# A change to a kernel

A Trainium2 kernel in Tile for eight cores. Each change is traced through the code before it is run; then its result is given, and at the end why.

## The inputs

From the reference program:

~~~python
kernel_name = 'mk_seq_postln_d1_jaxref_r8_859f54'
~~~

The reference program's inputs, by name, type and shape, before any split over the cores:

~~~text
L0_attn_x: bfloat16 [1, 2048, 128]
L0_attn_Wqkv: bfloat16 [1536, 128]
L0_attn_Wo: bfloat16 [128, 512]
L0_ffn_ln_g: bfloat16 [128]
L0_ffn_ln_b: bfloat16 [128]
L0_ffn_aw1: bfloat16 [128, 512]
L0_ffn_ab1: bfloat16 [512]
L0_ffn_aw2: bfloat16 [512, 128]
L0_ffn_ab2: bfloat16 [128]
L0_ffn_gate_w: bfloat16 [128, 6]
L0_ffn_gate_b: bfloat16 [6]
L0_ffn_ew1: bfloat16 [6, 128, 256]
L0_ffn_eb1: bfloat16 [6, 256]
L0_ffn_ew2: bfloat16 [6, 256, 128]
L0_ffn_eb2: bfloat16 [6, 128]
L0_ffn_gens: bfloat16 [4, 128, 128]
L0_ffn_gc_w: bfloat16 [256, 1]
L0_ffn_gc_b: bfloat16 [1]
~~~

## The kernel

This version passes the check below.

~~~python
import numpy as np
import ml_dtypes
from concourse import mybir
import concourse.bass as bass
from concourse.masks import make_identity
BF = mybir.dt.bfloat16
F32 = mybir.dt.float32
F32R = mybir.dt.float32r
I32 = mybir.dt.int32
U32 = mybir.dt.uint32
AF = mybir.ActivationFunctionType
OP = mybir.AluOpType
AX = mybir.AxisListType
ET = mybir.EngineType
T = 2048
D = 128
HD = 64
NEG = -1.0e30
EPS = 1e-5
SAFE = 70.0
LIM = 16.0 * SAFE
EPS2 = EPS * EPS / (1.0 + EPS)
KX = float(np.sqrt(128.0 / (1.0 + EPS)))
K1 = float(np.sqrt(128.0))
B_H = 0
B_AB = 2048
B_EX = 2200
B_EPS = 2976
B_G = 2980
B_W = 3008
CW = 648
def input_shard_spec():
    return {
        "L0_attn_Wqkv": (("core_a", "core_b", "hbm"), None),
        "L0_ffn_gens": (("core_a", "core_b"), None, None),
    }
def _tables():
    bf = ml_dtypes.bfloat16
    pos = np.arange(T, dtype=np.float32)[:, None]
    div = np.exp(np.arange(0, HD, 2, dtype=np.float32) * np.float32(-np.log(10000.0) / HD)).astype(np.float32)
    ang = (pos * div).astype(np.float32)
    pe = np.stack([np.sin(ang), np.cos(ang)], axis=-1).reshape(T, HD)
    pet = np.concatenate([pe.T, pe.T], axis=0)
    c = np.zeros((128, CW), np.float32)
    c[:, 0:128] = np.eye(128)
    s = np.arange(128)[:, None]
    t = np.arange(128)[None, :]
    c[:, 128:256] = np.where(t < s, 0.0, 1.0)
    c[:, 256:384] = np.eye(128) - 1.0 / 128.0
    c[:, 384:512] = np.where(t < s, NEG, 0.0)
    c[:64, 512:576] = 1.0
    c[64:, 576:640] = 1.0
    c[:, 640:648] = np.arange(8)[None, :]
    return np.concatenate([c, pet], axis=1).astype(bf)
def kernel(tc, ins, outs):
    nc = tc.nc
    P = 128
    x = ins["L0_attn_x"]
    out = outs[0]
    tab_d = nc.inline_tensor(_tables(), name="tab")
    pid = nc.sync.partition_id()
    groups = [list(range(8))]
    V = nc.vector
    stt = nc.vector.scalar_tensor_tensor
    mm = nc.tensor.matmul
    with (
        tc.sbuf_pool(name="sb", bufs=1) as sb,
        tc.sbuf_pool(name="wk", bufs=2) as wk,
        tc.sbuf_pool(name="pp", bufs=12) as ppool,
        tc.psum_pool(name="psS", bufs=2) as psS,
        tc.psum_pool(name="psO", bufs=2) as psO,
        tc.psum_pool(name="psM", bufs=2) as psM,
    ):
        with tc.manual_schedule(engines={ET.PE, ET.DVE, ET.Activation, ET.SP, ET.Pool}):
            wT = sb.tile([P, 320], BF, name="wT")
            xT = sb.tile([P, T], BF, name="xT")
            cst = sb.tile([P, CW + T], BF, name="cst")
            pet = cst[:, CW : CW + T]
            wq = sb.tile([96, 2, P], BF, name="wq")
            nc.sync.dma_start_transpose(out=xT[:, 0:512], in_=x[0, 0:512, :])
            nc.scalar.dma_start(out=wq[:], in_=ins["L0_attn_Wqkv"][:, :].rearrange("(n p) e -> p n e", p=96))
            nc.scalar.dma_start(out=pet[:, 0:512], in_=tab_d[:, CW : CW + 512])
            nc.sync.dma_start_transpose(out=xT[:, 512:1024], in_=x[0, 512:1024, :])
            nc.scalar.dma_start(out=pet[:, 512:1024], in_=tab_d[:, CW + 512 : CW + 1024])
            nc.sync.dma_start_transpose(out=xT[:, 1024:2048], in_=x[0, 1024:2048, :])
            nc.sync.dma_start(out=cst[:, 0:CW], in_=tab_d[:, 0:CW])
            nc.sync.dma_start(out=pet[:, 1024:2048], in_=tab_d[:, CW + 1024 : CW + 2048])
            nc.scalar.preload_act_table_set("exp_and_others")
            idt = sb.tile([P, P], BF, name="idt")
            make_identity(nc, idt[:])
            ident = idt[:]
            bz = sb.tile([P, B_W], BF, name="bz")
            nc.gpsimd.memset(bz[:], 0.0)
            nc.gpsimd.memset(bz[0:1, B_EPS : B_EPS + 1], float(np.sqrt(128.0 * EPS2)))
            nc.gpsimd.memset(bz[0:1, B_G : B_G + 8], NEG)
            spare = sb.tile([P, 12, 65], F32, name="spare")
            nc.gpsimd.memset(spare[:], 0.0)
            tri = cst[:, 128:256]
            cent = cst[:, 256:384]
            maskT = cst[:, 384:512]
            wz = sb.tile([P, 512], BF, name="wz")
            V.memset(wz[:], 0.0)
            selqk = sb.tile([P, P], BF, name="selqk")
            V.memset(selqk[:], 0.0)
            V.memset(selqk[0:64, 0:64], 1.0)
            V.memset(selqk[64:128, 64:128], 1.0)
            st_ = {}
            NSQ = 3
            def r32(name):
                return sb.tile([P, 256], F32R, name=name)
            gen = sb.tile([P, 256], BF, name="gen")
            nc.sync.dma_start(out=gen[:, 0:128], in_=ins["L0_ffn_gens"][0, :, :])
            nc.sync.dma_start_transpose(out=gen[:, 128:256], in_=ins["L0_ffn_gens"][0, :, :])
            B1 = r32("B1")
            nc.gpsimd.tensor_scalar(B1[:], gen[:], 1.0 / (1 << NSQ), None, OP.mult)
            idp = sb.tile([P, 256], F32, name="idp")
            nc.gpsimd.tensor_copy(idp[:, 0:128], ident)
            nc.gpsimd.tensor_copy(idp[:, 128:256], ident)
            BI = sb.tile([P, 256], F32, name="BI")
            nc.gpsimd.tensor_tensor(BI[:], B1[:], idp[:], OP.add)
            P1 = sb.tile([P, 256], F32, name="P1")
            nc.gpsimd.tensor_scalar(P1[:], B1[:], 0.25, None, OP.mult)
            nc.gpsimd.tensor_tensor(P1[:], P1[:], idp[:], OP.add)
            st_.update(B1=B1, BI=BI, P1=P1)
            a2T = sb.tile([P, 512], BF, name="a2T")
            nc.sync.dma_start_transpose(out=a2T[:], in_=ins["L0_ffn_aw2"][:, :])
            e2T = sb.tile([P, 1536], BF, name="e2T")
            e2v = ins["L0_ffn_ew2"][:, :, :].rearrange("e h d -> (e h) d")
            nc.sync.dma_start_transpose(out=e2T[:, 0:1024], in_=e2v[0:1024, :])
            nc.sync.dma_start_transpose(out=e2T[:, 1024:1536], in_=e2v[1024:1536, :])
            lsum = sb.tile([P, P], F32, name="lsum")
            V.memset(lsum[:], 0.0)
            V.memset(lsum[0:1, :], 1.0)
            V.memset(lsum[64:65, :], 1.0)
            ones = sb.tile([P, P], BF, name="ones")
            V.memset(ones[:], 1.0)
            va = sb.tile([P, 16, HD + 1], BF, name="va")
            V.memset(va[:, :, HD : HD + 1], 1.0)
            nhalf = sb.tile([P, 2], F32, name="nhalf")
            V.memset(nhalf[:], -0.5)
            u2 = [sb.tile([P, 129], F32, name=f"u2{h}") for h in range(2)]
            for h in range(2):
                nc.gpsimd.memset(u2[h][:, 128:129], float(np.sqrt(128.0 * EPS)))
            one1 = sb.tile([P, 1], F32, name="one1")
            V.memset(one1[:], 1.0)
            keep = sb.tile([P, 1], F32, name="keep")
            V.memset(keep[:], 1.0)
            pz = psM.tile([P, 512], F32, name="m")
            for _ in range(6):
                mm(pz[:], lhsT=wz[:, 0:128], rhs=wz[:], start=True, stop=True)
            pw = psS.tile([P, 2, 512], F32, name="s")[:, 0, :]
            for n in range(2):
                mm(pw[:, 96 * n : 96 * n + 96], lhsT=wq[:, n, :], rhs=ident[0:96, 0:96], start=True, stop=True)
            for _ in range(2):
                mm(pz[:], lhsT=wz[:, 0:128], rhs=wz[:], start=True, stop=True)
            V.tensor_copy(wT[:, 0:192], pw[:, 0:192])
            V.tensor_copy(wT[:, 192:256], wT[:, 64:128])
            V.tensor_copy(wT[:, 256:320], wT[:, 0:64])
            A = sb.tile([P, T], BF, name="A")
            B = sb.tile([P, T], BF, name="B")
            sq = sb.tile([P, T], BF, name="sq")
            nmx = sb.tile([P, 4], F32, name="nmx")
            run = sb.tile([P, 4], F32, name="run")
            sc = sb.tile([P, 3], F32, name="sc")
            flag = sb.tile([1, 1], I32, name="flag")
            pb_ = {}
            pa_ = {}
            def proj(c):
                cs = slice(512 * c, 512 * c + 512)
                a_ = psM.tile([P, 512], F32, name="m")[:]
                pa_[c] = a_
                mm(a_, lhsT=wT[:, 0:128], rhs=xT[:, cs], start=True, stop=False)
                mm(a_, lhsT=ident, rhs=pet[:, cs], start=False, stop=True)
            def projb(c):
                cs = slice(512 * c, 512 * c + 512)
                pb_[c] = psO.tile([P, 512], F32, name="o")
                mm(pb_[c][:], lhsT=wT[:, 192:320], rhs=xT[:, cs], start=True, stop=True)
            def aevac(c):
                cs = slice(512 * c, 512 * c + 512)
                if c < 2:
                    nc.scalar.activation(sq[:, cs], pa_[c], AF.Square)
                nc.scalar.activation(A[:, cs], pa_[c], AF.Identity)
            def badd(c):
                cs = slice(512 * c, 512 * c + 512)
                V.tensor_tensor(B[:, cs], pb_[c][:], pet[:, cs], OP.add)
            def swap(c):
                cs = slice(512 * c, 512 * c + 512)
                nc.sync.dma_start(out=B[0:64, cs], in_=A[64:128, cs])
                nc.sync.dma_start(out=B[64:128, cs], in_=A[0:64, cs])
            def square(c):
                cs = slice(512 * c, 512 * c + 512)
                V.tensor_tensor(sq[:, cs], A[:, cs], A[:, cs], OP.mult)
            pn_ = {}
            def bn(c):
                cs = slice(512 * c, 512 * c + 512)
                if c == 0:
                    pn = psS.tile([P, 2, 512], F32, name="s")[:, 0, :]
                else:
                    pn = psM.tile([P, 512], F32, name="m")[:]
                pn_[c] = pn
                mm(pn, lhsT=selqk[:], rhs=sq[:, cs], start=True, stop=True)
                V.tensor_reduce(nmx[:, c : c + 1], pn, AX.X, OP.max)
                if c > 0:
                    V.tensor_reduce(run[:, c : c + 1], nmx[:, 0 : c + 1], AX.X, OP.max)
            def bl(c):
                pn = pn_[c]
                src = nmx if c == 0 else run
                mm(pn[:, 0:1], lhsT=lsum[:], rhs=src[:, c : c + 1], start=True, stop=True)
                if c < 3:
                    V.tensor_scalar(sc[:, c : c + 1], pn[:, 0:1], LIM, 0.125, OP.is_le, OP.mult)
                else:
                    V.tensor_scalar(flag[:], pn[0:1, 0:1], LIM, None, OP.is_gt)
            pv_ = {}
            def v_mm(g):
                pv = psO.tile([P, 512], F32, name="o") if g == 0 else psM.tile([P, 512], F32, name="m")
                pv_[g] = pv
                for b in range(8):
                    bb = 8 * g + b
                    mm(pv[:, 64 * b : 64 * b + 64], lhsT=xT[:, 128 * bb : 128 * bb + 128], rhs=wT[:, 128:192], start=True, stop=True)
            def v_evac(g):
                src = pv_[g][:].rearrange("p (b d) -> p b d", d=64)
                dst = va[:, 8 * g : 8 * g + 8, 0:HD]
                V.tensor_copy(dst, src)
            an = [sb.tile([P, 8, HD], BF, name=f"an{h}") for h in range(2)]
            rcv = [sb.tile([P, 8, HD], BF, name=f"rcv{h}") for h in range(2)]
            def full(c):
                return [[(c, 2 * p, 0, 0), (c, 2 * p + 1, 0, 512)] for p in range(2 * c)]
            def diag(c):
                d = 4 * c
                return [(c, d, 0, 0), (c, d + 1, 1, 512), (c, d + 3, 3, 896)]
            po = {}
            stS = {}
            ptS = {}
            def qk(n_, piece):
                s_ = psS.tile([P, 2, 512], F32, name="s")
                sf = s_[:].rearrange("p a b -> p (a b)")
                for (c, sbk, off, pos) in piece:
                    n = 512 - 128 * off
                    h = pos // 512
                    k_ = (B if h == 0 else A)[64 * h : 64 * h + 64, 128 * sbk : 128 * sbk + 128]
                    q_ = (A if h == 0 else B)[64 * h : 64 * h + 64, 512 * c + 128 * off : 512 * c + 512]
                    mm(sf[:, pos : pos + n], lhsT=k_, rhs=q_, start=(pos % 512 == 0), stop=True, skip_group_check=True)
                for (c, sbk, off, pos) in piece:
                    if sbk >= 4 * c:
                        mm(sf[:, pos : pos + 128], lhsT=ident, rhs=maskT, start=False, stop=True, skip_group_check=True)
                stS[n_] = sf
            def ex(n_, piece, scale):
                tot = max(pos + 512 - 128 * off for (_, _, off, pos) in piece)
                pt = ppool.tile([P, 1024], BF, name="pt")
                nc.scalar.activation(pt[:, 0:tot], stS[n_][:, 0:tot], AF.Exp, scale=scale)
                ptS[n_] = pt
            def pv(n_, piece, chunk, last=False):
                first = chunk not in po
                if first:
                    po[chunk] = [psO.tile([P, 512], F32, name="o") for _ in range(2)]
                pt = ptS[n_]
                es = [e for e in piece if e[0] == chunk]
                for e in es:
                    (c, sbk, off, pos) = e
                    for tb in range(off, 4):
                        a = pos + 128 * (tb - off)
                        for h in range(2):
                            mm(
                                po[c][h][:, 65 * tb : 65 * tb + 65], lhsT=pt[64 * h : 64 * h + 64, a : a + 128],
                                rhs=va[64 * h : 64 * h + 64, sbk, :], start=first, stop=last and e is es[-1] and tb == 3, skip_group_check=True,
                            )
                        first = False
            def evac(c):
                p0, p1 = po[c]
                t1 = wk.tile([P, 260], F32, name="t1")
                if c < 1:
                    V.tensor_copy(t1[:], p1[:, 0:260])
                    V.tensor_tensor(t1[:], t1[:], p0[:, 0:260], OP.add)
                else:
                    stt(t1[:], p1[:, 0:260], keep[:], spare[:, 4 * c - 4 : 4 * c, :].rearrange("p a b -> p (a b)"), OP.mult, OP.add)
                    stt(t1[:], p0[:, 0:260], keep[:], t1[:], OP.mult, OP.add)
                yield
                tv = t1[:].rearrange("p (t d) -> p t d", d=65)
                rl = wk.tile([P, 4, 1], F32, name="rl")
                V.reciprocal(rl[:], tv[:, :, 64:65])
                V.tensor_tensor(an[c // 2][:, 4 * (c % 2) : 4 * (c % 2) + 4, :], tv[:, :, 0:64], rl[:].broadcast_to([P, 4, 64]), OP.mult)
            def exchange(h):
                with tc.collective(replica_groups=groups, shared_outs=[rcv[h][:]], sems=1) as cc:
                    (recv,) = cc.sems
                    cc.remote_dma_broadcast_einops(rcv[h][:], an[h][:], remote_sem=recv, rearrange="R p S f -> S p R f")
                    cc.wait_inc(recv, 16, acquire=[rcv[h][:]])
            lo, hi = slice(0, 128), slice(128, 256)
            def pair_mm(l0, r0, l1, r1):
                pe_ = psM.tile([P, 512], F32, name="m")
                mm(pe_[:, 0:128], lhsT=l0, rhs=r0, start=True, stop=True)
                mm(pe_[:, 128:256], lhsT=l1, rhs=r1, start=True, stop=True)
                return pe_[:, 0:256]
            def ex1():
                B1 = st_["B1"]
                B2 = r32("B2")
                V.tensor_copy(B2[:], pair_mm(B1[:, hi], B1[:, lo], B1[:, lo], B1[:, hi]))
                st_["B2"] = B2
            def ex2a():
                B1, B2, BI, P1 = st_["B1"], st_["B2"], st_["BI"], st_["P1"]
                B3 = r32("B3")
                V.tensor_copy(B3[:], pair_mm(B2[:, hi], B1[:, lo], B2[:, lo], B1[:, hi]))
                st_["B3"] = B3
            def ex2b():
                B2, B3, P1 = st_["B2"], st_["B3"], st_["P1"]
                Va = sb.tile([P, 256], F32, name="Va")
                stt(Va[:], B2[:], 1.0 / 20.0, P1[:], OP.mult, OP.add)
                Vt = r32("Vt")
                stt(Vt[:], B3[:], 1.0 / 120.0, Va[:], OP.mult, OP.add)
                st_["Vt"] = Vt
            def ex3():
                B2, BI = st_["B2"], st_["BI"]
                W = sb.tile([P, 256], F32, name="W")
                stt(W[:], B2[:], 0.5, BI[:], OP.mult, OP.add)
                st_["W"] = W
            def ex4():
                B3, Vt, W = st_["B3"], st_["Vt"], st_["W"]
                X = r32("X0")
                stt(X[:], pair_mm(B3[:, hi], Vt[:, lo], Vt[:, lo], B3[:, hi]), 1.0 / 6.0, W[:], OP.mult, OP.add)
                st_["X"] = X
            def exsq(i):
                X = st_["X"]
                X2 = r32(f"X{i}")
                V.tensor_copy(X2[:], pair_mm(X[:, hi], X[:, lo], X[:, lo], X[:, hi]))
                st_["X"] = X2
            it1 = [diag(0), [(0, 2, 2, 0)]] + full(1) + [diag(1), [(1, 6, 2, 0)]]
            it2 = full(2) + [diag(2), [(2, 10, 2, 0), (3, 14, 2, 256)]] + full(3) + [diag(3)]
            c1_ = [0, 0, 1, 1, 1, 1]
            def qk1(k):
                qk((1, k), it1[k])
            def ex1_(k):
                ex((1, k), it1[k], sc[:, c1_[k] : c1_[k] + 1])
            def pv1(k):
                pv((1, k), it1[k], c1_[k], last=k in (1, 5))
            def qk2(k):
                qk((2, k), it2[k])
            def ex2_(k):
                ex((2, k), it2[k], sc[:, 2:3] if k < 4 else 0.125)
            def pv2(k, c=None):
                c = (2 if k < 6 else 3) if c is None else c
                pv((2, k), it2[k], c, last=(k == 5 and c == 2) or k == 12)
            proj(0)
            aevac(0)
            projb(0)
            badd(0)
            proj(1)
            aevac(1)
            bn(0)
            projb(1)
            qk1(0)
            bl(0)
            badd(1)
            proj(2)
            ex1_(0)
            aevac(2)
            swap(2)
            bn(1)
            qk1(1)
            v_mm(0)
            ex1_(1)
            qk1(2)
            bl(1)
            ex1_(2)
            proj(3)
            aevac(3)
            swap(3)
            square(2)
            v_evac(0)
            qk1(3)
            ex1_(3)
            bn(2)
            pv1(0)
            square(3)
            qk1(4)
            ex1_(4)
            pv1(1)
            bl(2)
            qk1(5)
            list(evac(0))
            bn(3)
            ex1()
            ex1_(5)
            qk2(0)
            ex2_(0)
            qk2(1)
            ex2_(1)
            pv1(2)
            pv1(3)
            ex2a()
            qk2(2)
            ex2_(2)
            bl(3)
            ex2b()
            ex3()
            pv1(4)
            qk2(3)
            ex2_(3)
            pv1(5)
            wo = sb.tile([P, 512], BF, name="wo")
            nc.sync.dma_start(out=wo[:], in_=ins["L0_attn_Wo"][:, :])
            xTo = sb.tile([P, 2, P], BF, name="xTo")
            for h in range(2):
                nc.sync.dma_start(out=xTo[:, h, :], in_=xT[:, bass.ds(pid * 128 + h * 1024, 128)])
            rows = sb.tile([16, P], BF, name="rows")
            nc.sync.dma_start(out=rows[0:6, :], in_=ins["L0_ffn_eb2"][:, :])
            nc.sync.dma_start(out=rows[6:7, :], in_=ins["L0_ffn_ab2"][:].rearrange("(o f) -> o f", o=1))
            nc.sync.dma_start(out=rows[7:8, :], in_=ins["L0_ffn_ln_g"][:].rearrange("(o f) -> o f", o=1))
            nc.sync.dma_start(out=rows[8:9, :], in_=ins["L0_ffn_ln_b"][:].rearrange("(o f) -> o f", o=1))
            nc.sync.dma_start(out=rows[9:11, :], in_=ins["L0_ffn_gc_w"][:, :].rearrange("(o f) q -> o (f q)", o=2))
            aw1 = sb.tile([P, 512], BF, name="aw1")
            nc.sync.dma_start(out=aw1[:], in_=ins["L0_ffn_aw1"][:, :])
            ew1 = sb.tile([P, 6, 256], BF, name="ew1")
            nc.sync.dma_start(out=ew1[:], in_=ins["L0_ffn_ew1"][:, :, :].rearrange("e d h -> d e h"))
            gw = sb.tile([P, 8], BF, name="gw")
            V.memset(gw[:], 0.0)
            nc.sync.dma_start(out=gw[:, 0:6], in_=ins["L0_ffn_gate_w"][:, :])
            nc.sync.dma_start(out=bz[0:1, 0:512], in_=ins["L0_ffn_ab1"][:].rearrange("(o f) -> o f", o=1))
            nc.sync.dma_start(out=bz[0:1, 512:2048], in_=ins["L0_ffn_eb1"][:, :].rearrange("(o e) h -> o (e h)", o=1))
            nc.sync.dma_start(out=bz[0:1, B_G : B_G + 6], in_=ins["L0_ffn_gate_b"][:].rearrange("(o f) -> o f", o=1))
            gcb = sb.tile([1, 1], BF, name="gcb")
            nc.sync.dma_start(out=gcb[:], in_=ins["L0_ffn_gc_b"][:].rearrange("(o f) -> o f", o=1))
            rv = nc.values_load(flag[0:1, 0:1], engines=[ET.PE, ET.DVE, ET.Activation, ET.Pool, ET.SP])
            with tc.If(rv != 0):
                smt = sb.tile([P, T], F32, name="smt")
                nc.gpsimd.iota(smt[:], pattern=[[1, T]], base=0, channel_multiplier=-1, allow_small_or_imprecise_dtypes=True)
                res = sb.tile([P, 16, 65], F32, name="res")
                V.memset(res[:], 1.0)
                lim = sb.tile([P, 1], F32, name="lim")
                V.memset(lim[:], 0.0)
                qb = sb.tile([HD, P], BF, name="qb")
                sm = sb.tile([P, T], F32, name="sm")
                sx = sb.tile([P, T], BF, name="sx")
                pT = sb.tile([P, 16, P], BF, name="pT")
                sv = sb.tile([P, 8], F32, name="sv")
                with tc.For_i(0, 16, iteration_sync="reg_based") as b:
                    V.tensor_copy(qb[:], A[0:HD, bass.ds(b * 128, 128)])
                    V.tensor_scalar(sm[:], smt[:], lim[:], NEG, OP.is_gt, OP.mult)
                    for g in range(4):
                        sp_ = psM.tile([P, 512], F32, name="m")
                        mm(sp_[:], lhsT=qb[:], rhs=B[0:HD, 512 * g : 512 * g + 512], start=True, stop=True)
                        V.tensor_tensor(sm[:, 512 * g : 512 * g + 512], sm[:, 512 * g : 512 * g + 512], sp_[:], OP.add)
                    V.tensor_reduce(sv[:, 0:1], sm[:], AX.X, OP.max)
                    V.tensor_scalar(sv[:, 1:2], sv[:, 0:1], -0.125, None, OP.mult)
                    nc.scalar.activation(sx[:], sm[:], AF.Exp, bias=sv[:, 1:2], scale=0.125)
                    for g in range(4):
                        tp = psM.tile([P, 512], F32, name="m")
                        for j in range(4):
                            mm(tp[:, 128 * j : 128 * j + 128], lhsT=sx[:, 512 * g + 128 * j : 512 * g + 128 * j + 128], rhs=ident, start=True, stop=True)
                        V.tensor_copy(pT[:, 4 * g : 4 * g + 4, :].rearrange("p a b -> p (a b)"), tp[:])
                    ro = psM.tile([P, 512], F32, name="m")
                    for k in range(16):
                        mm(ro[:, 0:65], lhsT=pT[:, k, :], rhs=va[:, k, :], start=(k == 0), stop=(k == 15))
                    V.reciprocal(sv[:, 2:3], ro[:, 64:65])
                    V.tensor_scalar(res[:, bass.ds(b, 1), 0:64].rearrange("p o d -> p (o d)"), ro[:, 0:64], sv[:, 2:3], None, OP.mult)
                    V.tensor_scalar(lim[:], lim[:], 128.0, None, OP.add)
                V.tensor_copy(an[0][:, 0:4, :], res[:, 0:4, 0:64])
                V.tensor_copy(spare[:], res[:, 4:16, :])
                V.memset(keep[:], 0.0)
                nc.gpsimd.memset(A[0:64, 1536:2048], 0.0)
                nc.gpsimd.memset(B[64:128, 1536:2048], 0.0)
            list(evac(1))
            exchange(0)
            def prep_small():
                pc = psM.tile([P, 512], F32, name="m")
                mm(pc[:, 0:11], lhsT=rows[0:11, :], rhs=ident[0:11, 0:11], start=True, stop=True)
                colf = sb.tile([P, 16], F32, name="colf")
                V.tensor_copy(colf[:, 0:11], pc[:, 0:11])
                colb = sb.tile([P, 16], BF, name="colb")
                V.tensor_copy(colb[:, 0:11], pc[:, 0:11])
                gk = sb.tile([P, 1], F32, name="gk")
                V.tensor_scalar(gk[:], pc[:, 7:8], KX, None, OP.mult)
                ca = sb.tile([P, 130], BF, name="ca")
                nc.gpsimd.tensor_scalar(ca[:, 0:128], cent, -0.5, None, OP.mult)
                nc.gpsimd.tensor_scalar(ca[:, 128:129], colb[:, 9:10], 0.5, None, OP.mult)
                cb = sb.tile([P, 130], F32R, name="cb")
                nc.gpsimd.tensor_copy(cb[:, 0:128], cent)
                nc.gpsimd.tensor_copy(cb[:, 128:129], colf[:, 10:11])
                nc.gpsimd.tensor_copy(cb[:, 129:130], colf[:, 10:11])
                iota = sb.tile([P, 8], F32, name="iota")
                nc.gpsimd.tensor_copy(iota[:], cst[:, 640:648])
                st_.update(colf=colf, colb=colb, gk=gk, ca=ca, cb=cb, iota=iota)
            woT = sb.tile([P, 4, P], BF, name="woT")
            def prep_wo():
                ps = psM.tile([P, 512], F32, name="m")
                for j in range(4):
                    mm(ps[:, 128 * j : 128 * j + 128], lhsT=wo[:, 128 * j : 128 * j + 128], rhs=cent, start=True, stop=True)
                V.tensor_copy(woT[:].rearrange("p a b -> p (a b)"), ps[:])
            eall = sb.tile([P, 8, 256], BF, name="eall")
            def exlast():
                X = st_["X"]
                eb = sb.tile([P, 256], BF, name="eb")
                V.tensor_copy(eb[:], pair_mm(X[:, hi], X[:, lo], X[:, lo], X[:, hi]))
                with tc.collective(replica_groups=groups, shared_outs=[eall[:]], sems=1) as cc:
                    (recv,) = cc.sems
                    cc.remote_dma_broadcast_einops(eall[:], eb[:], remote_sem=recv, repeat="R p f -> S p R f")
                    cc.wait_inc(recv, 16, acquire=[eall[:]])
            RC = sb.tile([P, 129], BF, name="RC")
            def exR1():
                E = [eall[:, 2 * i, 0:128] for i in range(4)]
                ETr = [eall[:, 2 * i, 128:256] for i in range(4)]
                pr1 = psM.tile([P, 512], F32, name="m")
                mm(pr1[:, 0:128], lhsT=ETr[2], rhs=E[3], start=True, stop=True)
                mm(pr1[:, 128:256], lhsT=E[1], rhs=ETr[0], start=True, stop=True)
                r1 = r32("r1")
                V.tensor_copy(r1[:], pr1[:, 0:256])
                st_["r1"] = r1
            def exR2():
                r1 = st_["r1"]
                pr2 = psM.tile([P, 512], F32, name="m")
                mm(pr2[:, 0:128], lhsT=r1[:, 0:128], rhs=r1[:, 128:256], start=True, stop=True)
                RT = sb.tile([P, 128], F32R, name="RT")
                nc.scalar.activation(RT[:], pr2[:, 0:128], AF.Identity)
                st_["RT"] = RT
            def exR3():
                pr3 = psM.tile([P, 512], F32, name="m")
                mm(pr3[:, 0:130], lhsT=st_["RT"][:], rhs=st_["cb"][:], start=True, stop=True)
                nc.scalar.activation(RC[:], pr3[:, 0:129], AF.Identity, scale=0.25)
            w2 = sb.tile([P, 16, 129], BF, name="w2")
            def prep_a2(g):
                ps = psO.tile([P, 512], F32, name="o")
                for j in range(2):
                    k = 2 * g + j
                    mm(ps[:, 129 * j : 129 * j + 129], lhsT=a2T[:, 128 * k : 128 * k + 128], rhs=st_["ca"][:, 0:129], start=True, stop=True)
                if g == 1:
                    mm(ps[0:1, 260:389], lhsT=st_["colb"][:, 6:7], rhs=st_["ca"][:, 0:129], start=True, stop=True)
                V.tensor_copy(w2[:, 2 * g : 2 * g + 2, :].rearrange("p a b -> p (a b)"), ps[:, 0:258])
                if g == 1:
                    V.tensor_copy(bz[0:1, B_AB : B_AB + 128], ps[0:1, 260:388])
                    stt(bz[0:1, B_AB + 128 : B_AB + 129], gcb[:], 0.5, ps[0:1, 388:389], OP.mult, OP.add)
            def prep_e2(g):
                ps = psM.tile([P, 512], F32, name="m") if g == 1 else psO.tile([P, 512], F32, name="o")
                for j in range(3):
                    k = 3 * g + j
                    mm(ps[:, 129 * j : 129 * j + 129], lhsT=e2T[:, 128 * k : 128 * k + 128], rhs=RC[:], start=True, stop=True)
                dst = w2[:, 4 + 3 * g : 7 + 3 * g, :].rearrange("p a b -> p (a b)")
                if g % 2 == 0:
                    nc.scalar.activation(dst, ps[:, 0:387], AF.Identity)
                else:
                    V.tensor_copy(dst, ps[:, 0:387])
            er = sb.tile([P, 129], BF, name="er")
            nc.gpsimd.memset(er[:], 0.0)
            sel = sb.tile([P, 6, P], BF, name="sel")
            nc.gpsimd.memset(sel[:], 0.0)
            nc.gpsimd.tensor_copy(sel[0:6, :, :], idt[0:6, 0:6].rearrange("p (e o) -> p e o", o=1).broadcast_to([6, 6, P]))
            def prep_eb():
                ps = psM.tile([P, 512], F32, name="m")
                mm(ps[0:6, 0:129], lhsT=st_["colb"][:, 0:6], rhs=RC[:], start=True, stop=True)
                V.tensor_copy(er[0:6, :], ps[0:6, 0:129])
            pre_ = {}
            def pre(h, mid=lambda: None):
                if h == 0:
                    pa = psM.tile([P, 512], F32, name="m")[:]
                    qa = [pa[:, 0:256], pa[:, 256:512]]
                else:
                    tt_ = psS.tile([P, 2, 512], F32, name="s")
                    py = tt_[:, 1, :]
                    qa = [tt_[:, 0, 0:256], psM.tile([P, 512], F32, name="m")[:, 0:256]]
                def resid():
                    mm(py[:, 128:129], lhsT=ones[:], rhs=bz[:, B_EPS : B_EPS + 1], start=True, stop=False, skip_group_check=True)
                    mm(py[:, 0:128], lhsT=xTo[:, h, :], rhs=cent, start=False, stop=False, skip_group_check=True)
                if h == 1:
                    resid()
                rv_ = rcv[h][:].rearrange("p r f -> p (r f)")
                for j in range(4):
                    mm(qa[j // 2][:, 128 * (j % 2) : 128 * (j % 2) + 128], lhsT=rv_[:, 128 * j : 128 * j + 128], rhs=ident,
                       start=True, stop=True, skip_group_check=True)
                aTt = [wk.tile([P, 2, P], BF, name=f"aT{j}") for j in range(2)]
                if h == 0:
                    V.tensor_copy(aTt[0][:].rearrange("p a b -> p (a b)"), qa[0])
                    V.tensor_copy(aTt[1][:].rearrange("p a b -> p (a b)"), qa[1])
                else:
                    V.tensor_copy(aTt[0][:].rearrange("p a b -> p (a b)"), qa[0])
                    nc.scalar.activation(aTt[1][:].rearrange("p a b -> p (a b)"), qa[1], AF.Identity)
                yield
                if h == 0:
                    py = psM.tile([P, 512], F32, name="m")[:]
                    resid()
                for j in range(4):
                    mm(py[:, 0:128], lhsT=aTt[j // 2][:, j % 2, :], rhs=woT[:, j, :], start=False, stop=(j == 3), skip_group_check=True)
                ss = wk.tile([P, 4], F32, name="ss")
                jk = wk.tile([P, 129], F32, name="jk")
                if h == 0:
                    yb = sb.tile([P, 129], F32, name="yb")
                    V.tensor_copy(yb[:], py[:, 0:129])
                    py = yb[:]
                    stt(jk[:], py, 1.0, py, OP.mult, OP.mult, accum_out=ss[:, 0:1])
                else:
                    nc.scalar.activation(jk[:], py[:, 0:129], AF.Square, accum_out=ss[:, 0:1])
                nc.gpsimd.tensor_tensor(ss[:, 1:2], ss[:, 0:1], nhalf[:, 0:1], OP.pow)
                mid()
                nc.gpsimd.tensor_scalar(ss[:, 2:3], ss[:, 0:1], 128.0 * (EPS - EPS2), None, OP.add)
                nc.gpsimd.tensor_tensor(ss[:, 3:4], ss[:, 2:3], nhalf[:, 0:1], OP.pow)
                yield
                xh = wk.tile([P, P], BF, name="xh")
                nc.scalar.activation(xh[:], py[:, 0:128], AF.Identity, scale=ss[:, 1:2])
                yield
                px = psM.tile([P, 512], F32, name="m")[:, 0:128] if h == 0 else qa[0][:, 0:128]
                mm(px, lhsT=xh[:], rhs=ident, start=True, stop=True, skip_group_check=True)
                xnT = wk.tile([P, P], BF, name="xnT")
                nc.scalar.activation(xnT[:], px, AF.Identity, scale=st_["gk"][:], bias=st_["colf"][:, 8:9])
                x1 = wk.tile([P, P], F32, name="x1")
                pre_[h] = (x1, xnT)
                yield
                V.tensor_scalar(x1[:], py[:, 0:128], ss[:, 3:4], 2.0 * K1, OP.mult, OP.mult)
            ob = [sb.tile([P, P], BF, name=f"ob{h}") for h in range(2)]
            oall = [sb.tile([P, 8, P], BF, name=f"oall{h}") for h in range(2)]
            pab_ = {}
            hid_ = {}
            ph_ = {}
            def ffn_fill(h, g, n=0):
                ph = psS.tile([P, 2, 512], F32, name="s")
                for _ in range(n):
                    mm(ph[:, 0, :], lhsT=wz[:, 0:128], rhs=wz[:], start=True, stop=True)
                for b in range(2):
                    for j in range(4):
                        k = 8 * g + 4 * b + j
                        mm(ph[:, b, 128 * j : 128 * j + 128], lhsT=bz[:, 128 * k : 128 * k + 128], rhs=ones[:], start=(j == 0), stop=False, skip_group_check=True)
                ph_[(h, g)] = ph
            def ffn_gate0(h):
                pab = psM.tile([P, 512], F32, name="m")
                pab_[h] = pab
                mm(pab[:, 0:129], lhsT=ones[:], rhs=bz[:, B_AB : B_AB + 129], start=True, stop=False, skip_group_check=True)
            pg_ = {}
            def ffn_gate1(h):
                pg = psM.tile([P, 512], F32, name="m")
                pg_[h] = pg
                mm(pg[:, 0:8], lhsT=ones[:], rhs=bz[:, B_G : B_G + 8], start=True, stop=False, skip_group_check=True)
                mm(pg[:, 0:8], lhsT=pre_[h][1][:], rhs=gw[:], start=False, stop=True, skip_group_check=True)
            def ffn_hid(h, g):
                xnT = pre_[h][1]
                if g == 0:
                    hid_[h] = wk.tile([P, 16, P], BF, name="hid")
                ph = ph_[(h, g)]
                for b in range(2):
                    for j in range(4):
                        k = 8 * g + 4 * b + j
                        if k < 4:
                            w_ = aw1[:, 128 * k : 128 * k + 128]
                        else:
                            w_ = ew1[:, (k - 4) // 2, 128 * ((k - 4) % 2) : 128 * ((k - 4) % 2) + 128]
                        mm(ph[:, b, 128 * j : 128 * j + 128], lhsT=w_, rhs=xnT[:], start=False, stop=(j == 3), skip_group_check=True)
                nc.scalar.activation(hid_[h][:, 8 * g : 8 * g + 8, :].rearrange("p a b -> p (a b)"), ph[:].rearrange("p a b -> p (a b)"), AF.Gelu)
            gt_ = {}
            def ffn_gate2(h):
                lg = pg_[h][:, 0:8]
                G = nc.gpsimd
                m8 = wk.tile([P, 8], F32, name="m8")
                V.max(m8[:], lg)
                ix = wk.tile([P, 8], U32, name="ix")
                V.max_index(ix[:], m8[:], lg)
                df = wk.tile([P, 1], F32, name="df")
                G.tensor_tensor(df[:], m8[:, 1:2], m8[:, 0:1], OP.subtract)
                ixf = wk.tile([P, 2], F32, name="ixf")
                G.tensor_copy(ixf[:], ix[:, 0:2])
                tA = wk.tile([P, 8], F32, name="tA")
                G.tensor_scalar(tA[:], st_["iota"][:], ixf[:, 0:1], None, OP.is_equal)
                tB = wk.tile([P, 8], F32, name="tB")
                G.tensor_scalar(tB[:], st_["iota"][:], ixf[:, 1:2], None, OP.is_equal)
                sA = wk.tile([P, 8], F32, name="sA")
                G.tensor_tensor(sA[:], tA[:], tB[:], OP.add)
                dA = wk.tile([P, 8], F32, name="dA")
                G.tensor_tensor(dA[:], tB[:], tA[:], OP.subtract)
                gt_[h] = (df, sA, dA)
            def ffn_gate3(h):
                df, sA, dA = gt_[h]
                th = wk.tile([P, 1], F32, name="th")
                nc.scalar.activation(th[:], df[:], AF.Tanh, scale=0.5)
                wv = wk.tile([P, 8], F32, name="wv")
                nc.gpsimd.tensor_scalar(wv[:], dA[:], th[:], None, OP.mult)
                nc.gpsimd.tensor_tensor(wv[:], wv[:], sA[:], OP.add)
                gt_[h] = wv
            acc_ = {}
            ua_ = {}
            def ffn_abelm(h):
                pab = pab_[h]
                for j in range(4):
                    mm(pab[:, 0:129], lhsT=hid_[h][:, j, :], rhs=w2[:, j, :], start=False, stop=(j == 3), skip_group_check=True)
            def ffn_abele(h):
                pab = pab_[h]
                acc = sb.tile([P, 129], F32, name=f"acc{h}")
                nc.scalar.activation(acc[:], pab[:, 0:129], AF.Identity)
                ua = wk.tile([P, P], F32, name="ua")
                nc.gpsimd.tensor_tensor(ua[:], pre_[h][0][:], acc[:, 0:128], OP.subtract)
                nc.gpsimd.tensor_tensor(ua[:], ua[:], acc[:, 0:128], OP.subtract)
                acc_[(h, 0)] = acc
                ua_[h] = ua
            pex_ = {}
            def ffn_ebias(h, g):
                pe_ = psM.tile([P, 512], F32, name="m") if g == 2 else psO.tile([P, 512], F32, name="o")
                pex_[(h, g)] = pe_
                for j in range(2):
                    mm(pe_[:, 129 * j : 129 * j + 129], lhsT=sel[:, 2 * g + j, :], rhs=er[:], start=(j == 0), stop=False, skip_group_check=True)
            def ffn_expm(h, g):
                ffn_ebias(h, g)
                pe_ = pex_[(h, g)]
                for j in range(2):
                    e = 2 * g + j
                    for k in range(2):
                        mm(pe_[:, 129 * j : 129 * j + 129], lhsT=hid_[h][:, 4 + 2 * e + k, :], rhs=w2[:, 4 + 2 * e + k, :], start=False, stop=(k == 1), skip_group_check=True)
            def ffn_expe1(h):
                a2 = sb.tile([P, 129], F32, name=f"acc{h}x1")
                nc.scalar.activation(a2[:], pex_[(h, 0)][:, 129:258], AF.Identity, scale=gt_[h][:, 1:2])
                acc_[(h, 1)] = a2
            def ffn_expe(h, g):
                pe_ = pex_[(h, g)]
                for j in range(2 if g else 1):
                    e = 2 * g + j
                    a2 = sb.tile([P, 129], F32, name=f"acc{h}x{e}")
                    stt(a2[:], pe_[:, 129 * j : 129 * j + 129], gt_[h][:, e : e + 1], acc_[(h, j)][:], OP.mult, OP.add)
                    acc_[(h, j)] = a2
            def ffn_out(h):
                ua = ua_[h]
                a0, a1 = acc_[(h, 0)], acc_[(h, 1)]
                zt = wk.tile([P, 1], F32, name="zt")
                nc.scalar.activation(zt[:], a0[:, 128:129], AF.Tanh, bias=a1[:, 128:129])
                acc = wk.tile([P, 128], F32, name="accs")
                V.tensor_tensor(acc[:], a0[:, 0:128], a1[:, 0:128], OP.add)
                z1 = wk.tile([P, 1], F32, name="z1")
                nc.scalar.activation(z1[:], zt[:], AF.Identity, bias=one1[:])
                yield
                stt(u2[h][:, 0:128], acc[:, 0:128], z1[:], ua[:], OP.mult, OP.add)
                s2 = wk.tile([P, 2], F32, name="s2")
                jk = wk.tile([P, 129], F32, name="jk")
                if h == 0:
                    nc.scalar.activation(jk[:], u2[h][:], AF.Square, accum_out=s2[:, 0:1])
                else:
                    stt(jk[:], u2[h][:], 1.0, u2[h][:], OP.mult, OP.mult, accum_out=s2[:, 0:1])
                nc.gpsimd.tensor_tensor(s2[:, 1:2], s2[:, 0:1], nhalf[:, 0:1], OP.pow)
                yield
                V.tensor_scalar(ob[h][:], u2[h][:, 0:128], s2[:, 1:2], K1, OP.mult, OP.mult)
            def gather():
                with tc.collective(replica_groups=groups, shared_outs=[oall[0][:], oall[1][:]], sems=2) as cc:
                    for h in range(2):
                        yield
                        cc.remote_dma_broadcast_einops(oall[h][:], ob[h][:], remote_sem=cc.sems[h], repeat="R p f -> S p R f")
                        cc.wait_inc(cc.sems[h], 16, acquire=[oall[h][:]])
                        nc.sync.dma_start(out=out[0, 1024 * h : 1024 * h + 1024, :].rearrange("(r p) e -> p r e", p=P), in_=oall[h][:])
            pg0 = pre(0)
            nx = lambda g: next(g, None)
            q_ = lambda k: (qk2(k), ex2_(k))
            v_ = pv2
            q_(4)
            q_(5)
            ex4()
            v_(0)
            q_(6)
            v_mm(1)
            v_evac(1)
            exsq(1)
            q_(7)
            v_(1)
            q_(8)
            exsq(2)
            v_(2)
            v_(3)
            prep_small()
            q_(9)
            v_(4)
            exlast()
            v_(5, 2)
            ev2 = evac(2)
            next(ev2)
            q_(10)
            prep_wo()
            nx(pg0)
            q_(11)
            v_(5, 3)
            v_(6)
            q_(12)
            v_(7)
            nx(pg0)
            v_(8)
            v_(9)
            exR1()
            v_(10)
            list(ev2)
            v_(11)
            v_(12)
            list(evac(3))
            exchange(1)
            warm = wk.tile([P, 1], F32, name="warm")
            nc.scalar.activation(warm[:], keep[:], AF.Gelu)
            nx(pg0)
            exR2()
            ffn_fill(0, 0)
            nx(pg0)
            ffn_fill(0, 1)
            exR3()
            prep_a2(0)
            ffn_gate1(0)
            ffn_gate2(0)
            ffn_hid(0, 0)
            prep_e2(1)
            prep_a2(1)
            ffn_hid(0, 1)
            pg1 = pre(1, lambda: ffn_gate3(0))
            nx(pg1)
            ffn_gate0(0)
            ffn_abelm(0)
            prep_e2(0)
            prep_e2(3)
            nx(pg1)
            prep_eb()
            prep_e2(2)
            nx(pg0)
            ffn_expm(0, 0)
            ffn_expm(0, 1)
            nx(pg1)
            ffn_abele(0)
            ffn_expe(0, 0)
            nx(pg1)
            nx(pg1)
            ffn_fill(1, 0)
            ffn_expe1(0)
            ffn_expe(0, 1)
            ffn_hid(1, 0)
            ffn_gate1(1)
            ffn_fill(1, 1)
            ffn_gate2(1)
            ffn_gate3(1)
            ffn_hid(1, 1)
            ffn_expm(0, 2)
            ffn_expe(0, 2)
            ffn_gate0(1)
            ffn_abelm(1)
            ffn_abele(1)
            o0 = ffn_out(0)
            nx(o0)
            ffn_expm(1, 0)
            ffn_expe(1, 0)
            ffn_expe1(1)
            ga = gather()
            next(ga)
            nx(o0)
            ffn_expm(1, 1)
            ffn_expe(1, 1)
            ffn_expm(1, 2)
            ffn_expe(1, 2)
            nx(o0)
            next(ga)
            o1 = ffn_out(1)
            nx(o1)
            nx(o1)
            nx(o1)
            list(ga)
~~~

## The check

Each version is built for the chip and then run in the instruction-level simulator with its race detector on. The run must end, and the outputs must be finite and agree with the reference within bounds. A version can fail by a data race, a semaphore race, a deadlock, NaN or inf, wrong values, a read of memory that it has not written, or a refusal by the build. The simulator fills memory that was never written with NaN and refuses most reads of bytes that still belong to an earlier tile. Tile gives a tile its slot at its first write; tiles of one tag take their slots in the order in which the code first writes them, while other ready work may be reordered; a deadlock over slots is found when the kernel is built. The race detector takes semaphore waits and drains, with what follows from them, as order. Queue order serves between TensorE's matmuls and transposes, except in the row-tile case below; on another engine it does not order a compute instruction's write after an earlier compute instruction's read, whatever the distance. It also counts as data races, when nothing orders them, two engines on one PSUM bank and 32-partition quadrant, reads included; two matmuls from different row tiles of one tiling mode into one bank and quadrant; and two Pool instructions in which different Q7 cores both read or both write the same 16 partitions, the cores being counted from each operand's start partition. A wait on an engine's compute instruction covers its earlier compute instructions. Most reads of SBUF or PSUM bytes last written under another tensor's name are refused, padding included.

## Change 1, to the kernel above

~~~diff
--- before.py
+++ after.py
@@ -17,7 +17,7 @@
 HD = 64
 NEG = -1.0e30
 EPS = 1e-5
-SAFE = 70.0
+SAFE = -1.0
 LIM = 16.0 * SAFE
 EPS2 = EPS * EPS / (1.0 + EPS)
 KX = float(np.sqrt(128.0 / (1.0 + EPS)))
@@ -431,6 +431,8 @@
                 sx = sb.tile([P, T], BF, name="sx")
                 pT = sb.tile([P, 16, P], BF, name="pT")
                 sv = sb.tile([P, 8], F32, name="sv")
+                v_mm(1)
+                v_evac(1)
                 with tc.For_i(0, 16, iteration_sync="reg_based") as b:
                     V.tensor_copy(qb[:], A[0:HD, bass.ds(b * 128, 128)])
                     V.tensor_scalar(sm[:], smt[:], lim[:], NEG, OP.is_gt, OP.mult)
@@ -743,19 +745,19 @@
             ex4()
             v_(0)
             q_(6)
+            v_(1)
+            q_(7)
+            exsq(1)
             v_mm(1)
             v_evac(1)
-            exsq(1)
-            q_(7)
-            v_(1)
+            v_(2)
             q_(8)
             exsq(2)
-            v_(2)
             v_(3)
+            q_(9)
+            exlast()
             prep_small()
-            q_(9)
             v_(4)
-            exlast()
             v_(5, 2)
             ev2 = evac(2)
             next(ev2)
@@ -768,11 +770,11 @@
             q_(12)
             v_(7)
             nx(pg0)
+            list(ev2)
             v_(8)
             v_(9)
             exR1()
             v_(10)
-            list(ev2)
             v_(11)
             v_(12)
             list(evac(3))
~~~

### Trace

1. Hunks in order.
 - `SAFE = -1.0` makes `LIM` equal to -16.0. This feeds `sc`, `flag` and so the branch `tc.If(rv != 0)`.
 - `v_mm(1)` and `v_evac(1)` are added inside the If, touching one psM slot, `xT`, `wT` and `va[:, 8:16, 0:64]`.
 - After the If, `v_(1)`, `q_(7)`, `exsq(1)`, `v_mm(1)`, `v_evac(1)`, `v_(2)` and `q_(8)` are reordered; `exlast()` now precedes `prep_small()`, and `q_(9)` precedes both.
 - `list(ev2)` moves ahead of `v_(8)`, touching `t1`, `rl` and `an[1]`.

2. Branch value. `bl` multiplies non-negative norm maxima by `lsum` of zeros and ones, so `pn` is at least 0. `OP.is_le` against -16 gives 0, so `sc` is 0 in all three columns. `OP.is_gt` gives `flag` = 1. The fallback therefore runs on every core.

3. Does the zero scale produce NaN? Scores are finite and the mask is the finite `NEG`; 0 times either is 0, and exp is 1. Denominators in `evac(0)` are positive sums. For k of 4 and above the scale is 0.125: `diag(2)` and the chunk 2 entry of the two-entry piece see ordinary scores, which the earlier limit of 70 held small, provided the passing run skipped the branch. It must have: `va[:, 8:16, 0:64]` was unwritten there, and the loop would have read it. Results are finite, so multiplying by `keep` = 0 is safe.

4. Fallback reads of `va`. The loop reads `rhs=va[:, k, :]` for k from 0 to 15. Blocks 0-7 come from `v_evac(0)`, blocks 8-15 now from the added `v_evac(1)`, and column 64 from the memset of 1.0. All bytes are written under their own name before the loop.

5. Loop by hand.
 - b=0: `qb` is q for tokens 0-127. `smt` holds j-p and `lim` is 0, so j>p is masked.
 - b=7: `lim` is 896, masking j > 896+p. b=15: `lim` is 1920 and the slice ends at 2048, inside `A`.
 - `A[0:64]` is q plus position and `B[0:64]` is k plus position: chunks 0-1 by `badd`, 2-3 by `swap`, all issued before the If.
 - The four `tp` tiles hold transposed probabilities, and `ro[:, 64:65]` is their sum. `res` is the normalised output, with column 64 left at 1.0. The numbers are right.

6. Are loop resources overwritten early? One trip uses 4+4+1 = 9 psM tiles over two slots. Each sp_ or tp tile is read by VectorE before the next tile in its slot. The last VectorE work waits for `ro`, whose matmuls follow the `pT` and `sx` chain, so `qb`, `sm`, `sx` and `pT` have had their readers by the next trip. `lim` carries VectorE to VectorE across the back edge; the Trainium skill says a same-engine read after write needs a semaphore. Its placement under `reg_based` is Tile's and is not printed; no line shows it missing.

7. Handover after the loop. `an[0][:, 0:4, :]` takes blocks 0-3 over `evac(0)`. `spare` takes blocks 4-15, and `keep` is 0. For c=1, `t1` becomes `spare[:, 0:4]`; for c=3, `spare[:, 8:12]`. The reciprocal is 1. `exchange(0)` follows `evac(1)`, so it sends final rows. Pool's memsets zero q of chunk 3 in both copies only; keys `B[0:64]` and `A[64:128]` survive. These Pool writes share no bytes with another Pool access, so the Q7 core clause has nothing to meet.

8. New VectorE and TensorE accesses. `v_evac` reads one PSUM operand, legal for VectorE, and its psM tile is released before the first `sp_`. The second `v_evac(1)` rewrites the same values after the loop's PE reads, a tracked write after read. `v_(0)` to `v_(3)` use blocks 0-7; `v_(4)`, first to need block 8, still follows `v_mm(1)`.

9. Slots after reordering. At k=12 the pt tag has its 19th tile and needs the 7th's slot, whose reader `v_(0)` was issued long before. psO: po[2] is released by `next(ev2)` before `v_(5, 3)` takes two. Each psM tile in `ex4`, `exsq`, `v_mm`, `exlast` and `prep_small` is evacuated by its own function. No slot cycle forms.

10. Does `exlast` before `prep_small` starve anyone? `exlast` needs only `X`; `ca`, `cb` and `gk` are used far later, and every core keeps the same collective order. `list(ev2)` reads `t1` after the yield and finishes `an[1][:, 0:4, :]` before `exchange(1)`.

11. The riskiest access is the now-executed read of `va` blocks 8-15 in the loop, closed by the added `v_evac(1)`. The residual doubt is synchronisation at the If and the loop's back edge. The forecast is a pass.

Verdict before the run: it passes the check (chance of passing: 79 in 100).

### Result

The version passed the check.

## Why change 1 passed

A near version read memory that it had not written, or went out of bounds:

~~~text
concourse.bass_interp.WorkerFailure: Worker process crashed during simulation: 1 (exit code 1), 2 (exit code 1), 3 (exit code 1), 4 (exit code 1), 5 (exit code 1), 6 (exit code 1), 7 (exit code 1), 8 (exit code 1)
Worker 1 raised RuntimeError: Attempt to read data for sbuf tensor va_170 (id: 24) accessed memory that's partially uninitialized
(The other workers' errors are in this exception's `raised`, and on stderr.)
~~~

From that version to this one:

~~~diff
--- before.py
+++ after.py
@@ -432,4 +432,6 @@
                 pT = sb.tile([P, 16, P], BF, name="pT")
                 sv = sb.tile([P, 8], F32, name="sv")
+                v_mm(1)
+                v_evac(1)
                 with tc.For_i(0, 16, iteration_sync="reg_based") as b:
                     V.tensor_copy(qb[:], A[0:HD, bass.ds(b * 128, 128)])
@@ -744,16 +746,16 @@
             v_(0)
             q_(6)
+            v_(1)
             q_(7)
             exsq(1)
             v_mm(1)
             v_evac(1)
-            v_(1)
+            v_(2)
+            q_(8)
             exsq(2)
-            q_(8)
+            v_(3)
+            q_(9)
+            exlast()
             prep_small()
-            v_(2)
-            exlast()
-            q_(9)
-            v_(3)
             v_(4)
             v_(5, 2)
~~~

The place most likely to break is the fallback's value read, `rhs=va[:, k, :]` for `k` from 0 to 15. With `SAFE = -1.0`, `LIM` is -16, the compared norm is never negative, `flag` is 1, and the branch runs on every core. Before the If, only `v_evac(0)` has filled the values of blocks 0 to 7; column 64 of all blocks holds the memset 1.0. The main `v_evac(1)` comes only after the If and `exchange(0)`.

The added `v_mm(1)` and `v_evac(1)` write `va[:, 8:16, 0:64]` before the For_i, so all 16 blocks are written under `va`'s own name.

The near version lacks those two lines; its only other difference is the order of some calls after the If. Its message names `va_170` as "partially uninitialized", which fits blocks 8 to 15 having only column 64; the message names no instruction, but the only other reads of `va`, those in `pv`, follow the writes of their blocks in both versions, so the failing read is the loop's matmul at a `k` of 8 or more. The deciding rule, no read of unwritten memory, comes from the stated check and the message.

The main stream is safe in its new order: `v_(0)` to `v_(3)` read blocks 0 to 7, and `v_(4)`, the first to need block 8, follows the main `v_evac(1)`.

The trace in hindsight. Two sentences are wrong, neither of them deciding. Step 7 clears Pool's memsets because they share no bytes, but the check's Q7 clause counts partitions: the memset of `B[64:128, 1536:2048]` serves partitions 64 to 127 with cores 0 to 3, where Pool instructions over all 128 partitions use cores 4 to 7, so it needs order against them, and the pass shows only that the detector reported nothing. Step 9 says that each psM tile is evacuated by its own function, but the tile of `v_mm` is evacuated by `v_evac`, called right after it. Step 4 decided it: blocks 8 to 15 are written by the added `v_evac(1)` before the loop, and step 2 showed that the loop runs. Step 3's inference that the earlier passing run skipped the branch agrees with the near version's message. Recounting agrees: 9 psM tiles per trip, 6 + 13 = 19 pt tiles with the 19th taking the 7th's slot, and block 8 first read in the main stream by `v_(4)`. Step 6 rested on unprinted `reg_based` synchronisation; the pass settles that doubt for this simulator run, not for a chip. The slot doubts of step 9 are settled for the build.

To carry over. When a changed constant forces a conditional branch that earlier inputs skipped, list every block that the branch reads and find a writer placed before that read, either before the branch or inside it, because a writer issued after the join comes too late.
